# A change to a kernel

A Trainium2 kernel in raw Bass. Each change is traced through the code before it is run; then its result is given, and at the end why.

## The inputs

The reference program's inputs, by name, type and shape:

~~~text
x: float32 [100000, 64]
src: int32 [25000]
dst: int32 [25000]
edge_attr_3: float32 [25000, 3]
edge_weight: float32 [25000]
L0_gnn_w_proj: float32 [4, 64, 64]
L0_gnn_radial_score: float32 [4, 64]
L0_gnn_tangential_score: float32 [4, 64]
L0_gnn_radial_distance_scale: float32 []
L0_gnn_w_out: float32 [64, 64]
L1_gnn_nb_W: float32 [3, 64, 64]
L1_gnn_nb_b: float32 [3, 64]
L1_gnn_self_W: float32 [3, 64, 64]
L1_gnn_self_b: float32 [3, 64]
L1_gnn_att1_W: float32 [3, 128, 64]
L1_gnn_att1_b: float32 [3, 64]
L1_gnn_att2_W: float32 [3, 64, 1]
L1_gnn_att2_b: float32 [3, 1]
~~~

## The kernel

This version passes the check below. Parts that the changes do not touch are left out, as marked.

~~~python
from contextlib import ExitStack
import numpy as np
import concourse.bass as bass
from concourse import mybir
F32 = mybir.dt.float32
BF16 = mybir.dt.bfloat16
I32 = mybir.dt.int32
ALU = mybir.AluOpType
ACT = mybir.ActivationFunctionType
AX = mybir.AxisListType
ds = bass.ds
P = 128
N, F = 100000, 64
E = 25000
HEADS, LAYERS = 4, 3
H8 = 2 * HEADS
GAMMA, ZETA = -0.45, 1.05
LN_EPS = 1e-5
TE = 126
CARRY = TE
T = 200
HT = T // 2
SLOTS = T * TE
C = 4
NCH = T // C
RING = 5
DEEP = 24
ROWF = 2 * F + 1
GRP = 5
NG = T // GRP
EP_ = 125
PAIRS_IN = 2 * 16 * T // RING
ROWS_IN = PAIRS_IN + 16 * T // RING
SORT = 32768
SW = SORT // P
HALF = N // 2
OFFSET = 1 << 23
FLIP = -2147483648 + 32767
NOWHERE = 2.0e6
FAR = 1.0e6
T1 = 196
SL1 = T1 * P
RB1 = SL1 // 256
NC1 = T1 // C
USE_DST, USE_PUT, USE_POS = 0, 1, 2
LOW = -1.0e38
HUGE = 3.4028234663852886e38
HC = 8
KC = T // HC
SCAN = KC * TE
RW = 8
DCH = 96
DB = NCH
DA = DCH - DB
TAILP = (N - P * RW * DCH) // (2 * RW)
assert P * RW * DCH + 2 * RW * TAILP == N
def build(nc, a, out):
    ctx = ExitStack()
    with ctx:
        def sb(name, shape, dt=F32):
            return ctx.enter_context(nc.sbuf_tensor(name, shape, dt))
        def sem(name):
            return ctx.enter_context(nc.semaphore(name))
        def dram(name, shape, dt=F32):
            return nc.dram_tensor(name, shape, dt, kind="Internal").ap()
        def at(ap, offset, pattern):
            return bass.AP(tensor=ap.tensor, offset=offset, ap=pattern)
        key_d = dram("keys", (2, SORT))
        e_d = dram("edge_rows", (E, ROWF))
        dstf_d = dram("dst_float", (E, 1))
        NTROW = 128 + T * 128 + 128
        node_d = dram("tile_nodes", (2, NTROW))
        flag_d = dram("tile_flags", (2, 2, T))
# ... lines 74 to 84 left out
        S = regs[:, :].bitcast(BF16).rearrange("p (t e) -> p t e", e=P)
# ... lines 86 to 91 left out
        KA, KB = b1[:, 0:512], b1[:, 512:1024]
        NI = b1[:, 1024:1536].bitcast(I32)
        NF = b1[:, 1536:2048]
        EI = b1[:, 2048:2560].bitcast(I32)
        T1t, T2t = b1[:, 2560:3072], b1[:, 3072:3584]
        SG = b1[:, 4352:4368]
        PI = b1[:, 4368:4369].bitcast(I32)
        PB = b1[:, 4369:4376].bitcast(I32)
        TR = b1[0:HT, 4400:4400 + 512].bitcast(I32)
# ... lines 101 to 105 left out
        ND = ndf[:, 0:254].rearrange("r (q j) -> r q j", j=127)
# ... lines 107 to 109 left out
        NE = b1[0:HT, 9080:9080 + 252].rearrange("r (q j) -> r q j", j=126)
        NLt = b1[0:HT, 9600:9602]
        FUt = b1[0:HT, 9602:9604]
        NX = ndf[0:RB1, 254:512]
        NXr = b2[0:RB1, 2000:2258]
        EX, EXr = b2[0:RB1, 2300:2556], b2[0:RB1, 2600:2856]
        NP, EP = b2[0:RB1, 2900:3158], b2[0:RB1, 3200:3456]
        SC, SN = b2[0:RB1, 3500:3756], b2[0:RB1, 3800:4056]
        FULL = b2[0:RB1, 4060:4061]
        N48 = b2[0:RB1, 4061:4062]
        SMB = b2[0:RB1, 4100:4228].bitcast(BF16)
        PIX = [b2[0:RB1, 4300 + k * RB1:4300 + (k + 1) * RB1] for k in range(2)]
        PADT = b1[0:1, 9700:9828]
        INIT = b1[0:100, 10000:11000]
        node = [sb("node0", [P, T])]
        scat_i = [sb(f"scat_i{o}", [P, n_], I32) for o, n_ in enumerate((T, T1))]
        own_i = sb("own_i", [P, T1], I32)
        far_i = sb("far_i", [P, T1], I32)
# ... lines 128 to 131 left out
        G = sb("G", [P, 2, C, 2, F])
        XC = sb("XC", [P, 2, C, 2, F])
        SQ = sb("SQ", [P, 2, C, 2, F])
        VS = sb("VS", [P, 2, C, F])
        TS = sb("TS", [P, 2, C, F])
# ... lines 137 to 141 left out
        GR = regs[:, 0:DEEP * 8 * F].rearrange("p (r c d f) -> p r c d f", c=C, d=2, f=F)
        ROW = b2[:, 6000:6000 + 2 * C * ROWF].rearrange("p (b c f) -> p b c f", b=2, f=ROWF)
        DT = [regs[0:F + 1, k * GRP * P:(k + 1) * GRP * P] for k in range(2)]
        SE = sb("SE", [P, T, 2])
        Zs = [t_[:, :, :, :, :].rearrange("p b c d f -> p (b c d f)").rearrange("p (c h f) -> p c h f", c=C, f=F) for t_ in (G, XC)]
        ZTs = [SQ[:, :, :, :, :].rearrange("p b c d f -> p (b c d f)"), den[:, 1024:2048]]
        LGP = regs[:, 9480:9480 + T * H8]
        BT = den[:, 3200:4000].rearrange("p (t h) -> p t h", h=HEADS)
        NB = [den[:, k * 512:(k + 1) * 512].rearrange("p (t e) -> p t e", e=P) for k in range(2)]
        STg = [den[:, 2048 + k * 512:2560 + k * 512].rearrange("p (t e) -> p t e", e=P) for k in range(2)]
        IDS = den[0:64, 0:SCAN + 2]
        SQn = den[0:64, 0:SCAN]
        SAME = regs[0:64, 0:SCAN + 1]
        NEG = regs[0:64, 3160:3160 + SCAN + 1]
        SL = regs[0:64, 6320:6320 + SCAN]
        SP_ = regs[0:64, 9480:9480 + SCAN]
# ... lines 158 to 160 left out
        FLS = den[0:F, 4000:4400].rearrange("f (t k) -> f t k", k=2)
        AF, AB, BF_, BB = [den[0:F, k * 200:(k + 1) * 200] for k in range(4)]
        CF = den[0:F, 1024:1424].rearrange("f (k t) -> f k t", k=2)
        CT = den[0:HT, 1424:1680].rearrange("r (q f) -> r q f", f=F)
        FLB = [sb(f"FLB{o}", [F, 2, T]) for o in range(1)]
# ... lines 166 to 170 left out
        TAB = regs[:, 9500:9884].bitcast(BF16).rearrange("p (k j) -> p k j", k=3)
        four = lambda ap: ap.rearrange("p c d f -> p (c d) f")
        LR = [[regs[:, 6400 + b * 768 + n_ * 256:6656 + b * 768 + n_ * 256].rearrange("p (k f) -> p k f", f=F) for n_ in range(3)] for b in range(2)]
# ... lines 174 to 177 left out
        QI = [regs[:, 11880 + k * T1:11880 + (k + 1) * T1].bitcast(I32) for k in range(3)]
        far_r = regs[:, 12468:12468 + T1]
        ER = regs[0:RB1, 12670:12798].bitcast(BF16).rearrange("r (q j) -> r q j", q=2)
        FT = [den[:, b * 256:(b + 1) * 256] for b in range(2)]
        F12 = [den[:, 512 + b * 512:1024 + b * 512] for b in range(2)]
        HH = [den[:, 1536 + b * 256:1792 + b * 256] for b in range(2)]
        RB = [XC[:, b, 0:2].rearrange("p c d f -> p (c d f)").bitcast(BF16) for b in range(2)]
        OH = [SQ[:, b, 0:2].rearrange("p c d f -> p (c d f)").bitcast(BF16) for b in range(2)]
        PICK = [den[:, 1024 + k * 256:1280 + k * 256] for k in range(C)]
        Z = [den[:, 2048 + b * 256:2304 + b * 256].rearrange("p (k f) -> p k f", f=F) for b in range(2)]
        MR, PF, PB_, MT, DEGR = [den[0:RB1, 2560 + k * 256:2816 + k * 256] for k in range(5)]
        B1, B2, CARF, CARB = [den[0:1, 3840 + k * 100:3840 + k * 100 + RB1] for k in range(4)]
        X2 = den[0:1, 4240:4242]
        SUM = [G[:, b, 0:2].rearrange("p c d f -> p (c d) f") for b in range(2)]
# ... lines 192 to 198 left out
        farf = sb("farf", [P, T1])
        steps = sb("steps", [P, 256])
        row_of = sb("row_of", [P, 1])
        perm_i = [perm0, VAL1[:, :].bitcast(I32)]
        posv = VAL0[:, :]
        smr = sb("smr", [RB1, 257])
        SWAP = sb("SWAP", [P, P])
# ... lines 206 to 218 left out
        bank = [ctx.enter_context(nc.psum_tensor(f"bank{i}", [P, 512], F32)) for i in range(8)]
        s = {}
        def signal(name):
            if name not in s:
                s[name] = sem(name)
            return s[name]
# ... lines 225 to 239 left out
        def staged(n, stages):
            for i in range(n + max(lag for lag, _ in stages)):
                for lag, fn in stages:
                    if 0 <= i - lag < n:
                        fn(i - lag)
        def flat8(t_, b):
            return t_[:, b].rearrange("p c d f -> p (c d f)")
        def pair_major(t_):
            return t_[:, 0:T1].rearrange("p (c h q) -> p q h c", q=2, h=2)
        def by_pair(t_):
            return t_.rearrange("p (q h) f -> p q h f", h=2)
        def by_half(t_):
            return t_.rearrange("p (h q) f -> p q h f", h=2)
        def early(c):
            return isinstance(c, int) and c < 2
        def tiles(c, shift=0):
            return slice(c * C + shift, c * C + shift + C) if isinstance(c, int) else ds(c * C + shift, C)
        def one(c, k):
            return slice(c * C + k, c * C + k + 1) if isinstance(c, int) else ds(c * C + k, 1)
        def bc(ap, n):
            return ap.unsqueeze(len(ap.shape)).broadcast_to([*ap.shape, n])
        ctx.enter_context(nc.allow_non_contiguous_dma(reason="columns of flags, biases and ends of tiles"))
        block = ctx.enter_context(nc.Block())
        def dense_rows(ap, c):
            if isinstance(c, int):
                return ap[0:P * RW * DCH, :].rearrange("(p c r) f -> c p r f", c=DCH, r=RW)[c]
            return ap[0:P * RW * DCH, :].rearrange("(p c r) f -> c p r f", c=DCH, r=RW)[ds(c, 1)].rearrange("o p r f -> (o p) r f")
        def dense_tail(ap, u):
            return ap[P * RW * DCH:N, :].rearrange("(p u r) f -> u p r f", u=2, r=RW)[u]
        dBuf = list(zip(dX, dC, dQ))
        assert all(len(range(k, DA + 2, 3)) == (DA + 2) // 3 for k in range(3))
        RUN_A, RUN_B = ("da", 0, 0), ("da", DA + 2, (DA + 2) // 3)
        LOOP_A, LOOP_B = ("dl", 0, 0), ("dl", DB, DB // 2)
        def dense_stores(k):
            return len(range(k, DA + 2, 3))
        def dense_first(v, tag, c, k, n, j, buf):
            X_, C_, _ = buf[k]
            v.wait_ge(signal(f"{tag[0]}_in{k}"), (j + (tag[2] + 1)) * 16)
            v.tensor_reduce(dstat[0:n, k, 0], X_[0:n], AX.X, ALU.add)
            v.drain()
            v.scalar_tensor_tensor(C_[0:n], dstat[0:n, k, 0].unsqueeze(2).broadcast_to([n, RW, F]), -1.0 / F,
                                   X_[0:n], ALU.mult, ALU.add).then_inc(signal(f"{tag[0]}_cen"), 1)
        def dense_second(v, tag, c, k, n, buf):
            v.wait_ge(signal(f"{tag[0]}_sq"), c + (tag[1] + 1))
            v.tensor_reduce(dstat[0:n, k, 1], buf[k][2][0:n], AX.X, ALU.add).then_inc(signal(f"{tag[0]}_var"), 1)
        def dense_third(v, tag, c, k, n, buf):
            X_, C_, _ = buf[k]
            v.wait_ge(signal(f"{tag[0]}_std"), c + (tag[1] + 1))
            v.reciprocal(dstat[0:n, k, 2], dstat[0:n, k, 2])
            v.drain()
            v.scalar_tensor_tensor(C_[0:n], C_[0:n], 0.0,
                                   dstat[0:n, k, 2].unsqueeze(2).broadcast_to([n, RW, F]), ALU.max, ALU.mult)
            v.drain()
            v.tensor_tensor(X_[0:n], X_[0:n], C_[0:n], ALU.add).then_inc(signal(f"{tag[0]}_done"), 1)
        def dense_square(s_, tag, c, k, n, buf):
            s_.wait_ge(signal(f"{tag[0]}_cen"), c + (tag[1] + 1))
            s_.activation(buf[k][2][0:n], buf[k][1][0:n], ACT.Square).then_inc(signal(f"{tag[0]}_sq"), 1)
        def dense_root(s_, tag, c, k, n, buf):
            s_.wait_ge(signal(f"{tag[0]}_var"), c + (tag[1] + 1))
            s_.activation(dstat[0:n, k, 2], dstat[0:n, k, 1], ACT.Sqrt, bias=eps_c[0:n, :], scale=1.0 / F).then_inc(signal(f"{tag[0]}_std"), 1)
        def dense_sp(sp, tag, src, dst):
            t_ = tag
            def load(c, k, j):
                if j is not None:
                    sp.wait_ge(signal(f"{t_[0]}_out{k}"), (j + t_[2]) * 16)
                if isinstance(c, int) and c >= DA:
                    sp.dma_start(dX[k][0:TAILP], dense_tail(src, c - DA)).then_inc(signal(f"{t_[0]}_in{k}"), 16)
                else:
                    sp.dma_start(dX[k], dense_rows(src, c)).then_inc(signal(f"{t_[0]}_in{k}"), 16)
            def store(c, k):
                sp.wait_ge(signal(f"{t_[0]}_done"), c + (t_[1] + 1))
                if isinstance(c, int) and c >= DA:
                    sp.dma_start(dense_tail(dst, c - DA), dX[k][0:TAILP]).then_inc(signal(f"{t_[0]}_out{k}"), 16)
                else:
                    sp.dma_start(dense_rows(dst, c), dX[k]).then_inc(signal(f"{t_[0]}_out{k}"), 16)
            for c in range(3):
# ... lines 316 to 327 left out
        def dense_dve(v, tag):
            t_, parts = tag, lambda c: P if not isinstance(c, int) or c < DA else TAILP
            dense_first(v, t_, 0, 0, P, 0, dBuf)
            dense_first(v, t_, 1, 1, P, 0, dBuf)
# ... lines 332 to 345 left out
        def dense_act(s_, tag):
            t_, parts = tag, lambda c: P if not isinstance(c, int) or c < DA else TAILP
            dense_square(s_, t_, 0, 0, P, dBuf)
            turns = (DA - 1) // 3
            with s_.Fori(0, turns) as j:
                for k in range(3):
                    dense_square(s_, t_, j * 3 + k + 1, (k + 1) % 3, P, dBuf)
                    dense_root(s_, t_, j * 3 + k, k, P, dBuf)
            for c in range(3 * turns, DA + 2):
                if c + 1 < DA + 2:
                    dense_square(s_, t_, c + 1, (c + 1) % 3, parts(c + 1), dBuf)
                dense_root(s_, t_, c, c % 3, parts(c), dBuf)
        def pairs_sp(sp):
            for c in range(NCH + 1):
                if c < NCH:
                    b = c % 2
                    if c >= 2:
                        sp.wait_ge(signal(f"dl_out{b}"), 16 * (c // 2))
                    sp.dma_start(dBuf[b][0], dense_rows(a["x"], c + DA)).then_inc(signal(f"dl_in{b}"), 16)
                if c:
                    e, b = c - 1, (c - 1) % 2
                    sp.wait_ge(signal("g_row"), e + 1)
                    sp.dma_start(at(e_d, e * C * ROWF, [[T * ROWF, EP_], [1, C * ROWF]]),
                                 ROW[0:EP_, b].rearrange("p c f -> p (c f)")).then_inc(signal(f"e_out{b}"), 16)
                    sp.wait_ge(signal("dl_done"), e + 1)
                    sp.dma_start(dense_rows(x1_d, e + DA), dBuf[b][0]).then_inc(signal(f"dl_out{b}"), 16)
            for b in range(2):
                sp.wait_ge(signal(f"dl_out{b}"), 16 * (NCH // 2))
        def norm_dve(v, tag, c, b, dtag, buf, rows):
            flat = lambda t_: t_[:, b].rearrange("p c d f -> p (c d) f")
            v.tensor_reduce(stat[:, b, 0], rows, AX.X, ALU.add)
            v.drain()
            v.scalar_tensor_tensor(flat(XC), bc(stat[:, b, 0], F), -1.0 / F, rows, ALU.mult, ALU.add).then_inc(signal(f"{tag}_cen"), 1)
            if c:
                dense_third(v, dtag, c - 1, 1 - b, P, buf)
            v.wait_ge(signal(f"{tag}_sq"), c + 1)
            v.tensor_reduce(stat[:, b, 1], flat(SQ), AX.X, ALU.add).then_inc(signal(f"{tag}_var"), 1)
            dense_first(v, dtag, c, b, P, c // 2, buf)
            v.wait_ge(signal(f"{tag}_std"), c + 1)
            v.reciprocal(stat[:, b, 2], stat[:, b, 2])
            v.drain()
            v.scalar_tensor_tensor(flat(XC), flat(XC), 0.0, bc(stat[:, b, 2], F), ALU.max, ALU.mult)
            v.drain()
        def norm_act(s_, tag, c, b, dtag, buf):
            if c:
                dense_root(s_, dtag, c - 1, 1 - b, P, buf)
            s_.wait_ge(signal(f"{tag}_cen"), c + 1)
            s_.activation(SQ[:, b], XC[:, b], ACT.Square).then_inc(signal(f"{tag}_sq"), 1)
            s_.wait_ge(signal(f"{tag}_var"), c + 1)
            s_.activation(stat[:, b, 2], stat[:, b, 1], ACT.Sqrt, bias=eps_c[:, :], scale=1.0 / F).then_inc(signal(f"{tag}_std"), 1)
            dense_square(s_, dtag, c, b, P, buf)
        def pair_need(c):
            return (32 * C) * (c // RING + 1)
        def rows_need(q):
            return PAIRS_IN + (16 * GRP) * (q // RING + 1)
        def pairs(ap):
            return ap.rearrange("p c f -> p (c f)")
        def build_S_sp(sp, tag, o):
            def step(c, b, j):
                if not early(c):
                    sp.wait_ge(signal(f"{tag}_made{b}"), j)
                off = 128 + c * 512
                src = node_d[o:o + 1, off:off + 512] if isinstance(c, int) else node_d[o:o + 1, ds(off, 512)]
                sp.dma_start(NB[b].rearrange("p t e -> p (t e)"), src.broadcast_to([P, 512])).then_inc(signal(f"{tag}_ids{b}"), 16)
            pipelined(sp, [(0, step)])
        def build_S_dve(v, tag, o):
            def step(c, b, j):
                v.wait_ge(signal(f"{tag}_ids{b}"), (j + 1) * 16)
                v.tensor_tensor(S[:, tiles(c), :], NB[b], bc(node[o][:, tiles(c)], P), ALU.is_equal).then_inc(signal(f"{tag}_made{b}"), 1)
            pipelined(v, [(0, step)])
            v.drain()
            v.tensor_copy(SE[:, :, :], S[:, :, TE:])
            v.drain().then_inc(signal(f"{tag}_S"), 1)
        def carry_dve(v, tag, i=0):
            nl, fu = FLB[0][:, 0, :], FLB[0][:, 1, :]
            m = T - 1
            v.wait_ge(signal(f"{tag}_fl_c"), NCH * (i + 1))
            v.tensor_tensor(AF, nl, fu, ALU.mult)
            v.tensor_tensor(AB[:, 0:m], nl[:, 0:m], fu[:, 1:T], ALU.mult)
            v.tensor_tensor(BF_[:, 0:m], nl[:, 0:m], FLS[:, 0:m, 1], ALU.mult)
            v.tensor_tensor(BB[:, 0:m], nl[:, 0:m], FLS[:, 1:T, 0], ALU.mult)
            v.memset(CF[:, :, :], 0.0)
            v.drain()
            v.tensor_tensor_scan(CF[:, 0, 1:T], AF[:, 0:m], BF_[:, 0:m], 0.0, ALU.mult, ALU.add)
            v.tensor_tensor_scan(CF[:, 1, 0:m][:, ::-1], AB[:, 0:m][:, ::-1], BB[:, 0:m][:, ::-1], 0.0, ALU.mult, ALU.add)
            v.drain().then_inc(signal(f"{tag}_carry"), 1)
            v.wait_ge(signal(f"{tag}_carry_t"), i + 1)
            v.tensor_copy(CT.rearrange("r q f -> r (q f)"), bank[0][0:HT, 0:256]).then_inc(signal(f"{tag}_carry"), 1)
        def carry_pe(pe, tag, i=0):
            pe.wait_ge(signal(f"{tag}_carry"), 2 * i + 1)
            for q in range(4):
                ins = pe.transpose(bank[0][0:HT, q * F:(q + 1) * F], CF[:, q // 2, (q % 2) * HT:(q % 2 + 1) * HT], ident[0:F, 0:F])
            ins.then_inc(signal(f"{tag}_carry_t"), 1)
        def carry_sp(sp, tag, big, i=0):
            sp.wait_ge(signal(f"{tag}_carry"), 2 * i + 2)
            for q in range(4):
                sp.dma_start(big[CARRY + q // 2:CARRY + q // 2 + 1, (q % 2) * HT:(q % 2 + 1) * HT, :], CT[:, q, :]).then_inc(signal(f"{tag}_carried"), 16)
        def L0_sp(sp):
            for h in range(H8):
# ... lines 445 to 448 left out
                sp.dma_start(IDS[rows, SCAN + 1:SCAN + 2], at(node_d, 128 + KC * 128, [[KC * 128, HC], [1, 1]])).then_inc(signal("scan_ids"), 16)
            for n_ in range(2):
                sp.wait_ge(signal("ends_up"), n_ + 1)
                sp.dma_start(crow[0:1, 0:320], ccol[0:64, 0:5]).then_inc(signal("ends_row"), 16)
                sp.wait_ge(signal("carry_row"), n_ + 1)
                sp.dma_start(ccol[0:64, 5:7], carr[0:1, 0:128]).then_inc(signal("carry_col"), 16)
            sp.dma_start(FLB[0][:, :, :], at(flag_d, 0, [[0, F], [1, 2 * T]])).then_inc(signal("flags"), 16)
            sp.wait_ge(signal("alpha_out"), 4)
            build_S_sp(sp, "s0", 0)
            carry_sp(sp, "m", big1)
        def L0_pool(g, top):
            def step(c, b, j):
                g.wait_ge(signal("n_rows"), c + 1)
                g.sem_inc(signal("turn"), 1)
                for k in range(C):
                    g.indirect_dma_start(x1_d, bass.IndirectOffsetOnAxis(ap=idx_s[:, b, k:k + 1], axis=0), G[:, b, k, 0, :], None,
                                         bounds_check=top, oob_is_err=False).then_inc(signal(f"n_out{b}"), 16)
            pipelined(g, [(0, step)])
            for b in range(2):
                g.wait_ge(signal(f"n_out{b}"), 16 * C * (NCH // 2))
            g.sem_inc(signal("x1_fixed"), 1)
        def segment_ends(v, data, op0, op1, first, mask):
            v.tensor_tensor_scan(SP_, mask[:, 0:SCAN], data, first, op0, op1)
            v.tensor_tensor_scan(SQn[:, ::-1], mask[:, 1:SCAN + 1][:, ::-1], data[:, ::-1], first, op0, op1)
            v.drain()
            v.tensor_copy(ccol[0:64, 0:1], SP_[:, SCAN - 1:SCAN])
            v.tensor_copy(ccol[0:64, 1:2], SQn[:, 0:1]).then_inc(signal("ends_up"), 1)
        def row_carry(v, n_, is_max):
            R = crow[0:1, 0:320].rearrange("o (q k) -> o q k", k=5)
            last, frst, lp, ln_, full = [R[:, :, k] for k in range(5)]
            m = 63
            A_, B_ = carr[0:1, 128:192], carr[0:1, 192:256]
            A2_, B2_ = carr[0:1, 256:320], carr[0:1, 320:384]
            O = carr[0:1, 0:128].rearrange("o (q k) -> o q k", k=2)
            first = LOW if is_max else 0.0
            v.wait_ge(signal("ends_row"), 16 * (n_ + 1))
            v.memset(O, first)
            v.tensor_tensor(A_[:, 0:m], lp[:, 1:64], full[:, 0:m], ALU.mult)
            v.tensor_tensor(A2_[:, 0:m], ln_[:, 0:m], full[:, 1:64], ALU.mult)
            if is_max:
# ... lines 489 to 495 left out
                op0, op1 = ALU.add, ALU.max
            else:
                v.tensor_tensor(B_[:, 0:m], lp[:, 1:64], last[:, 0:m], ALU.mult)
                v.tensor_tensor(B2_[:, 0:m], ln_[:, 0:m], frst[:, 1:64], ALU.mult)
# ... lines 500 to 503 left out
            v.drain().then_inc(signal("carry_row"), 1)
            v.wait_ge(signal("carry_col"), 16 * (n_ + 1))
        def L0_dve(v):
            v.wait_ge(signal("e_in"), 16 * 3)
            for c in range(NCH):
                b = c % 2
                v.wait_ge(signal(f"ring{c % RING}"), pair_need(c))
                rows = GR[:, c % DEEP]
                norm_dve(v, "g", c, b, LOOP_A, dBuf, rows.rearrange("p c d f -> p (c d) f"))
# ... lines 513 to 555 left out
            for q in range(4):
                n_ = min(8, KC - 8 * q)
                v.wait_ge(signal("sm_back"), q + 1)
                B = bank[4 + q % 2][0:TE, 0:n_ * 64].rearrange("p (k r h c) -> p k r h c", r=2, h=HEADS, c=HC)
# ... lines 560 to 567 left out
            def weigh(c, b, j):
                if not early(c):
                    v.wait_ge(signal("m_tp"), c - 1)
                v.tensor_tensor(Zs[b], big1[:, tiles(c), :].unsqueeze(2).broadcast_to([P, C, HEADS, F]),
                                bc(BT[:, tiles(c), :], F), ALU.mult).then_inc(signal("m_z"), 1)
# ... lines 573 to 575 left out
            def guard(c, b, j):
                v.wait_ge(signal("n_sum"), c + 1)
                x_ = bank[b][:, 0:C * F]
                hi, lo = pairs(VS[:, b]), SQ[:, b].rearrange("p c d f -> p (c d f)")[:, 0:C * F]
                v.tensor_scalar(hi, x_, 0.0, HUGE, ALU.max, ALU.min)
                v.tensor_scalar(lo, x_, 0.0, -HUGE, ALU.min, ALU.max)
                v.drain()
                v.tensor_tensor(hi, hi, lo, ALU.add).then_inc(signal("n_safe"), 1)
            def renew(c, b, j):
                v.wait_ge(signal("n_proj"), c + 1)
                if not early(c):
                    v.wait_ge(signal(f"n_out{b}"), j * (16 * C))
                v.tensor_tensor(G[:, b, :, 0, :], bank[4 + b][:, 0:C * F].rearrange("p (c f) -> p c f", f=F), big2[:, tiles(c), :], ALU.add)
                v.tensor_copy(idx_s[:, b, :], scat_i[0][:, tiles(c)])
                v.drain().then_inc(signal("n_rows"), 1)
            pipelined(v, [(0, guard), (2, renew)])
        def L0_act(s_):
# ... lines 593 to 597 left out
            def rows_t(q):
                b = q % 2
                s_.wait_ge(signal("d_tp"), q + 1)
                if q >= 2:
                    s_.wait_ge(signal("d_lg"), q - 1)
                s_.activation(DT[b][:, 0:3 * P], bank[2 * b][0:F + 1, 0:3 * P], ACT.Copy)
                s_.activation(DT[b][:, 3 * P:5 * P], bank[2 * b + 1][0:F + 1, 0:2 * P], ACT.Copy).then_inc(signal("d_ev"), 1)
            def logits(q):
                s_.wait_ge(signal("d_lg"), q + 1)
                s_.activation(LGPk[:, q % GRP * GRP:(q % GRP + 1) * GRP, :, q // GRP],
                              bank[4 + q % 2][:, 0:GRP * H8].rearrange("p (k h) -> p k h", h=H8), ACT.Copy).then_inc(signal("lg_ready"), 1)
            LGPk = LGP.rearrange("p (k h c) -> p k h c", k=KC, h=H8)
            staged(NG, [(0, rows_t), (1, logits)])
            SLk = SL.rearrange("q (k e) -> q k e", e=TE)
            for q in range(7):
                n_ = min(4, KC - 4 * q)
                s_.wait_ge(signal("sm_t"), q + 1)
                s_.activation(SLk[:, 4 * q:4 * q + n_, :], bank[q % 2][0:64, 0:n_ * P].rearrange("q (k e) -> q k e", e=P)[:, :, 0:TE], ACT.Copy).then_inc(signal("sm_in"), 1)
            s_.wait_ge(signal("sm_sub"), 1)
            s_.activation(SL, SL, ACT.Exp).then_inc(signal("sm_exp"), 1)
            def out_t(c, b, j):
                s_.wait_ge(signal("m_tp"), c + 1)
                s_.activation(ZTs[b][:, 0:512], bank[2 * b][:, :], ACT.Copy)
                s_.activation(ZTs[b][:, 512:1024], bank[2 * b + 1][:, :], ACT.Copy).then_inc(signal("m_ev"), 1)
            def out_v(c, b, j):
                s_.wait_ge(signal("m_mm"), c + 1)
                s_.activation(pairs(VS[:, b]), bank[4 + b][:, 0:C * F], ACT.Copy, scale=1.0 / HEADS).then_inc(signal("m_v"), 1)
                s_.activation(big1[:, tiles(c), :], bank[4 + b][:, 0:C * F].rearrange("p (c f) -> p c f", f=F), ACT.Copy, scale=1.0 / HEADS)
            pipelined(s_, [(0, out_t), (1, out_v), (2, lambda c, b, j: ends_act(s_, "m", c, b, j))])
            def widen(c, b, j):
                if not early(c):
                    s_.wait_ge(signal("n_sum"), c - 1)
                    s_.sem_inc(signal("turn"), 1)
                s_.activation(STg[b], S[:, tiles(c), :], ACT.Copy).then_inc(signal("n_st"), 1)
            def out_g(c, b, j):
                s_.wait_ge(signal("n_tp"), c + 1)
                s_.activation(pairs(TS[:, b]), bank[2 + b][:, 0:C * F], ACT.Copy).then_inc(signal("n_gt"), 1)
            s_.wait_ge(signal("m_carry_t"), 1)
            pipelined(s_, [(0, widen), (1, out_g)])
        def ends_act(s_, tag, c, b, j, base=0):
            s_.wait_ge(signal(f"{tag}_fl"), c + (base + 1))
            s_.sem_inc(signal("turn"), 1)
            s_.activation(FLS[:, tiles(c), :], bank[6 + b][0:F, 0:2 * C].rearrange("f (c k) -> f c k", k=2), ACT.Copy).then_inc(signal(f"{tag}_fl_c"), 1)
        def ends_pe(pe, tag, ready, c, b, j, base=0, base2=0):
            pe.wait_ge(signal(ready), c + (base + 1))
            if not early(c):
                pe.wait_ge(signal(f"{tag}_fl_c"), c + (base2 - 1))
            pe.sem_inc(signal("turn"), 1)
            for k in range(C):
                ins = pe.matmul(bank[6 + b][0:F, 2 * k:2 * k + 2], VS[:, b, k, :], SE[:, one(c, k), :].rearrange("p o k -> p (o k)"), start=True, stop=True)
            ins.then_inc(signal(f"{tag}_fl"), 1)
        def L0_pe(pe):
            def turn(q):
                b = q % 2
                pe.wait_ge(signal(f"ring{q % RING}"), rows_need(q))
                if q >= 2:
                    pe.wait_ge(signal("d_ev"), q - 1)
                for k in range(GRP):
                    ins = pe.transpose(bank[2 * b + k // 3][0:F + 1, (k % 3) * P:(k % 3 + 1) * P], big[:, q * GRP + k, 0:F + 1], ident[:, :])
                ins.then_inc(signal("d_tp"), 1)
            def score(q):
                b = q % 2
                pe.wait_ge(signal("d_ev"), q + 1)
                if q >= 2:
                    pe.wait_ge(signal("lg_ready"), q - 1)
                for k in range(GRP):
                    ins = pe.matmul(bank[4 + b][:, k * H8:(k + 1) * H8], DT[b][:, k * P:(k + 1) * P], A2[0:F + 1, :], start=True, stop=True)
                ins.then_inc(signal("d_lg"), 1)
# ... lines 666 to 685 left out
            def turn_z(c, b, j):
                pe.wait_ge(signal("m_z"), c + 1)
                for q in range(2):
                    for k in range(C):
                        ins = pe.transpose(bank[2 * b + q][:, k * P:(k + 1) * P], Zs[b][:, k, 2 * q:2 * q + 2, :].rearrange("p h f -> p (h f)"), ident[:, :])
                ins.then_inc(signal("m_tp"), 1)
            def project(c, b, j):
                pe.wait_ge(signal("m_ev"), c + 1)
                for k in range(C):
                    for q in range(2):
                        ins = pe.matmul(bank[4 + b][:, k * F:(k + 1) * F], ZTs[b][:, q * 512 + k * P:q * 512 + (k + 1) * P], wm[:, q, :],
                                        start=(q == 0), stop=(q == 1))
                ins.then_inc(signal("m_mm"), 1)
# ... lines 699 to 701 left out
            def total(c, b, j):
                pe.wait_ge(signal("n_st"), c + 1)
                for k in range(C):
                    ins = pe.matmul(bank[b][:, k * F:(k + 1) * F], STg[b][:, k, :], big1[:, one(c, k), :].rearrange("p o f -> p (o f)"), start=True, stop=True)
                ins.then_inc(signal("n_sum"), 1)
            def turn_g(c, b, j):
                pe.wait_ge(signal("n_safe"), c + 1)
                for q in range(C // 2):
                    ins = pe.transpose(bank[2 + b][:, q * P:(q + 1) * P], pairs(VS[:, b, 2 * q:2 * q + 2, :]), ident[:, :])
                ins.then_inc(signal("n_tp"), 1)
            def out_proj(c, b, j):
                pe.wait_ge(signal("n_gt"), c + 1)
                if not early(c):
                    pe.wait_ge(signal("n_rows"), c - 1)
                for q in range(C // 2):
                    ins = pe.matmul(bank[4 + b][:, q * P:(q + 1) * P], pairs(TS[:, b, 2 * q:2 * q + 2, :]), wo[:, :], start=True, stop=True)
                ins.then_inc(signal("n_proj"), 1)
            pe.wait_ge(signal("m_carried"), 16 * 4)
            pipelined(pe, [(0, total), (1, turn_g), (2, out_proj)])
        def order1_tiles_sp(sp):
            sp.wait_ge(signal("decoded1"), 1)
            sp.dma_start(at(same_d, 0, [[256, RB1], [1, 256]]), SMB).then_inc(signal("flags1"), 16)
            sp.dma_start(cross_d, smr[48:49, 256:257]).then_inc(signal("flags1"), 16)
        def ring_need(use, i):
            k = i % RING
            return ROWS_IN + (16 * C) * (use * len(range(k, NC1, RING)) + i // RING + 1)
        def ahead(g, use, order, issue):
            for i, c in enumerate(order):
                landed = signal(f"ring{i % RING}")
                if i >= RING:
                    g.wait_ge(landed, ring_need(use, i - RING))
                for u in range(C * c, C * c + C):
                    issue(u).then_inc(landed, 16)
        def ahead_done(eng, use):
            for k in range(RING):
                eng.wait_ge(signal(f"ring{k}"), ROWS_IN + (16 * C) * ((use + 1) * len(range(k, NC1, RING))))
        FORWARD, REVERSED = list(range(NC1)), list(range(NC1))[::-1]
        def order_of(l):
            return REVERSED if l else FORWARD
        def half_need(b, l, i):
            return 16 * (l * len(range(b, NC1, 2)) + i // 2 + 1)
        def L1_pool(g, top):
            ahead(g, USE_POS, FORWARD, lambda u: g.indirect_dma_start(
                DCc[:, u:u + 1], None, pos_d, bass.IndirectOffsetOnAxis(ap=far_i[:, u:u + 1], axis=0), bounds_check=top, oob_is_err=False))
            ahead_done(g, USE_POS)
            g.sem_inc(signal("pos_in"), 1)
            for c in range(NC1):
# ... lines 749 to 751 left out
                for k in range(C):
                    for d, ix in enumerate((own_i, far_i)):
                        grp, u = d * C + k, tile_of(c, k)
                        g.indirect_dma_start(G[:, b, grp // 2, grp % 2, :], None, x1_d, bass.IndirectOffsetOnAxis(ap=ix[:, u:u + 1], axis=0),
                                             bounds_check=top, oob_is_err=False).then_inc(signal(f"h_in{b}"), 16)
            g.wait_ge(signal("pos_split"), 1)
            for c in range(NC1):
# ... lines 759 to 765 left out
            for c in range(NC1):
                b = c % 2
                g.wait_ge(signal("q2_fin"), c + 1)
                for k in range(C):
                    u = tile_of(c, k)
                    g.indirect_dma_start(out, bass.IndirectOffsetOnAxis(ap=scat_i[1][:, u:u + 1], axis=0), SUM[b][:, k, :], None,
                                         bounds_check=top, oob_is_err=False).then_inc(signal(f"f_out{b}"), 16)
            for b in range(2):
                g.wait_ge(signal(f"f_out{b}"), 16 * C * len(range(b, NC1, 2)))
        def sums_of(ap, c):
            return ap[C * P * c:C * P * (c + 1), :].rearrange("(k e) f -> e k f", e=P)
        def tile_of(c, grp):
            return C * c + 2 * (grp % 2) + grp // 2
        def L1_sp(sp):
# ... lines 780 to 810 left out
            for l in range(LAYERS):
                def spread(c, l=l):
                    b = c % 2
                    if l or c >= 2:
                        sp.wait_ge(signal("o_hot"), l * NC1 + c - 1)
                    sp.dma_start(RB[b], row_d[:, C * P * c:C * P * (c + 1)].broadcast_to([P, C * P])).then_inc(signal(f"o_ids{b}"), 16)
                def store(c, l=l):
                    sp.wait_ge(signal("q_out"), l * NC1 + c + 1)
                    sp.dma_start(sums_of(xt_d[l], c), TS[:, c % 2]).then_inc(signal(f"q_stored{c % 2}"), 16)
                def load(c):
                    b = c % 3
                    if c >= 3:
                        sp.wait_ge(signal("q2_fin"), c - 2)
                    sp.dma_start(LR[b][0].rearrange("p k f -> p (k f)"), base_d[c]).then_inc(signal(f"q2_ld{b}"), 16)
                    for n_ in range(2):
                        sp.dma_start(LR[b][1 + n_], sums_of(xt_d[n_], c)).then_inc(signal(f"q2_ld{b}"), 16)
                if l < 2:
                    staged(NC1, [(0, spread), (5, store)])
                    for b in range(2):
                        sp.wait_ge(signal(f"q_stored{b}"), 16 * len(range(b, NC1, 2)) * (l + 1))
                    sp.sem_inc(signal("table"), 1)
                else:
                    for b in range(2):
                        sp.wait_ge(signal(f"h_stored{b}"), 16 * len(range(b, NC1, 2)))
                    staged(NC1, [(0, spread), (2, load)])
        def L1_dve(v):
# ... lines 837 to 883 left out
            for l in range(LAYERS):
                rowsum_dve(v, l)
                aggregate_dve(v, l)
                if l < 2:
                    v.wait_ge(signal("s_bt"), NC1 * (l + 1))
                    for c in REVERSED:
                        lo, hi = 2 * P * c, 2 * P * (c + 1)
                        v.drain()
                        v.tensor_tensor_scan(ownT[:, lo:hi][:, ::-1], sameB[:, lo + 1:hi + 1][:, ::-1], ownT[:, lo:hi][:, ::-1],
                                             ownT[:, hi:hi + 1] if c < NC1 - 1 else 0.0, ALU.mult, ALU.max).then_inc(signal("h_own"), 1)
        def rowsum_dve(v, l):
            v.wait_ge(signal("r_sig"), l + 1)
# ... lines 896 to 899 left out
            def both(i0, i1):
                v.tensor_tensor_scan(PF, smr[:, 0:256], MT, i0, ALU.mult, ALU.add)
                v.tensor_tensor_scan(PB_[:, ::-1], smr[:, 1:257][:, ::-1], MT[:, ::-1], i1, ALU.mult, ALU.add)
                return v.drain()
# ... lines 904 to 948 left out
        def aggregate_dve(v, l):
            def hot(c):
                v.wait_ge(signal(f"o_ids{c % 2}"), half_need(c % 2, l, c))
                if c >= 2:
                    v.wait_ge(signal("o_mm"), l * NC1 + c - 1)
                v.tensor_scalar(OH[c % 2], RB[c % 2], row_of[:, 0:1], None, ALU.is_equal).then_inc(signal("o_hot"), 1)
# ... lines 955 to 967 left out
            def scan(c):
                lo, hi = 2 * P * c, 2 * P * (c + 1)
                if c:
                    v.wait_ge(signal("s_scan"), l * NC1 + c)
                v.wait_ge(signal("z_t"), l * NC1 + c + 1)
                v.tensor_tensor_scan(ownT[:, lo:hi], sameB[:, lo:hi], bank[c % 2][:, 0:256], ownT[:, lo - 1:lo] if c else 0.0, ALU.mult, ALU.add).then_inc(signal("s_scan"), 1)
                if c == NC1 - 1:
                    v.drain().then_inc(signal("s_last"), 1)
                    v.wait_ge(signal("s_swap"), l + 1)
                    v.scalar_tensor_tensor(ownT[:, hi - 1:hi], bank[6][:, 480:481], crossB[:, 0:1], ownT[:, hi - 1:hi], ALU.mult, ALU.add)
                    v.drain().then_inc(signal("s_last"), 1)
            def final(c):
                b, d = c % 2, c % 3
                v.wait_ge(signal(f"q2_ld{d}"), 48 * (c // 3 + 1))
                v.tensor_tensor(LR[d][1], LR[d][1], LR[d][2], ALU.add)
                v.wait_ge(signal("s_bt"), l * NC1 + c + 1)
                if c >= 2:
                    v.wait_ge(signal(f"f_out{b}"), 16 * C * (c // 2))
                v.tensor_tensor(SUM[b], bank[6 + b][:, 0:256].rearrange("p (k f) -> p k f", f=F), LR[d][0], ALU.add)
                v.drain()
                v.tensor_tensor(by_pair(SUM[b]), by_pair(SUM[b]), by_half(LR[d][1]), ALU.add).then_inc(signal("q2_fin"), 1)
# ... lines 989 to 993 left out
                def fill(i, l=l, order=order):
                    c, b = order[i], i % 2
                    if l == 0:
                        norm_act(s_, "h", c, b, LOOP_B, bBuf)
                        s_.wait_ge(signal("h_xc"), c + 1)
                        s_.activation(far[:, C * c:C * c + C, :].rearrange("p k f -> p (k f)"), flat8(XC, b)[:, 256:512], ACT.Copy).then_inc(signal("h_cc"), 1)
                    s_.wait_ge(signal("h_t"), l * NC1 + i + 1)
                    if l == 0:
                        s_.activation(ownT[:, 256 * c:256 * c + 256], bank[b][:, 0:256], ACT.Copy)
                    s_.activation(FT[b], bank[b][:, 256:512], ACT.Copy).then_inc(signal("h_e1"), 1)
                def e2(i, l=l):
                    b = i % 2
                    s_.wait_ge(signal("h_m1"), l * NC1 + i + 1)
                    s_.activation(F12[b][:, 0:256], bank[2 + b][:, 0:256], ACT.Relu, bias=bias1[:, 0, l:l + 1])
                    s_.activation(F12[b][:, 256:512], bank[2 + b][:, 256:512], ACT.Relu, bias=bias1[:, 1, l:l + 1]).then_inc(signal("h_e2"), 1)
                def e3(i, l=l):
                    b = i % 2
                    s_.wait_ge(signal("h_m2"), l * NC1 + i + 1)
                    if l or i >= 2:
                        s_.wait_ge(signal("h_m3"), l * NC1 + i - 1)
                    s_.activation(HH[b], bank[4 + b][:, 0:256], ACT.Relu, bias=bias2[:, l:l + 1]).then_inc(signal("h_e3"), 1)
# ... lines 1015 to 1024 left out
                def rows(c, l=l):
                    b = c % 2
                    s_.wait_ge(signal("s_bt"), l * NC1 + c + 1)
                    if l or c >= 2:
                        s_.wait_ge(signal(f"q_stored{b}"), half_need(b, l, c) - 16)
                    s_.activation(by_half(TS[:, b]), by_pair(bank[6 + b][:, 0:256].rearrange("p (k f) -> p k f", f=F)), ACT.Copy).then_inc(signal("q_out"), 1)
                if l < 2:
                    staged(NC1, [(0, rows)])
        def L1_pe(pe):
# ... lines 1034 to 1038 left out
            for l in range(LAYERS):
                order = order_of(l)
                def turn(i, l=l, order=order):
# ... lines 1042 to 1048 left out
                    else:
                        pe.wait_ge(signal(f"ring{i % RING}"), ring_need(USE_POS + l, i))
                        for q in range(2):
                            ins = pe.transpose(bank[b][:, (2 + q) * P:(3 + q) * P], far[:, C * c + 2 * q:C * c + 2 * q + 2, :].rearrange("p h f -> p (h f)"), ident[:, :])
                    ins.then_inc(signal("h_t"), 1)
                def m1(i, l=l, order=order):
                    c, b = order[i], i % 2
                    pe.wait_ge(signal("h_e1"), l * NC1 + i + 1)
                    if l:
                        pe.wait_ge(signal("h_own"), (l - 1) * NC1 + i + 1)
                    if l or i >= 2:
                        pe.wait_ge(signal("h_e2"), l * NC1 + i - 1)
                    pe.matmul(bank[2 + b][:, 0:256], wb[:, 0, l, :], ownT[:, 256 * c:256 * c + 256], start=True, stop=True)
                    pe.matmul(bank[2 + b][:, 256:512], wb[:, 1, l, :], FT[b], start=True, stop=True).then_inc(signal("h_m1"), 1)
                def m2(i, l=l):
                    b = i % 2
                    pe.wait_ge(signal("h_e2"), l * NC1 + i + 1)
                    if l or i >= 2:
                        pe.wait_ge(signal("h_e3"), l * NC1 + i - 1)
                    pe.matmul(bank[4 + b][:, 0:256], at1[:, 0, l, :], F12[b][:, 0:256], start=True, stop=False)
                    pe.matmul(bank[4 + b][:, 0:256], at1[:, 1, l, :], F12[b][:, 256:512], start=False, stop=True).then_inc(signal("h_m2"), 1)
                def m3(i, l=l, order=order):
                    c = order[i]
                    pe.wait_ge(signal("h_e3"), l * NC1 + i + 1)
                    pe.matmul(bank[6][0:RB1, 0:256], at2[:, l, 48 - c:48 - c + RB1], HH[i % 2], start=(i == 0), stop=(i == NC1 - 1)).then_inc(signal("h_m3"), 1)
# ... lines 1074 to 1086 left out
                def bring(c, l=l):
                    b = c % 2
                    pe.wait_ge(signal("o_hot"), l * NC1 + c + 1)
                    if c >= 2:
                        pe.wait_ge(signal("o_val"), l * NC1 + c - 1)
                    for k in range(C):
                        for part in range(3):
                            ins = pe.matmul(bank[2 + 2 * b + k // 2][:, (k % 2) * 256:(k % 2) * 256 + 256], OH[b][0:RB1 + 1, k * P:(k + 1) * P],
                                            TAB[0:RB1 + 1, part, :], start=(part == 0), stop=(part == 2))
                    ins.then_inc(signal("o_mm"), 1)
                def turn_z(c, l=l):
                    b = c % 2
                    pe.wait_ge(signal("z_done"), l * NC1 + c + 1)
                    if c >= 2:
                        pe.wait_ge(signal("s_scan"), l * NC1 + c - 1)
                    for q in range(2):
                        ins = pe.transpose(bank[b][:, q * P:(q + 1) * P], Z[b][:, 2 * q:2 * q + 2, :].rearrange("p h f -> p (h f)"), ident[:, :])
                    ins.then_inc(signal("z_t"), 1)
# ... lines 1105 to 1120 left out
        def _(sp):
# ... lines 1122 to 1143 left out
            sp.wait_ge(signal("floats_made"), 1)
            sp.dma_start(dstf_d[0:full * SW, :].rearrange("(p j) w -> p (j w)", j=SW), NF[0:full, 0:SW]).then_inc(signal("tables_out"), 16)
            sp.dma_start(dstf_d[full * SW:E, :].rearrange("(p j) w -> p (j w)", p=1), NF[full:full + 1, 0:part]).then_inc(signal("tables_out"), 16)
            sp.dma_start(pos_d.rearrange("(p j) w -> p (j w)", p=100), INIT).then_inc(signal("tables_out"), 16)
            sp.wait_ge(signal("sorted"), 1)
# ... lines 1149 to 1168 left out
        def _(v):
# ... lines 1170 to 1209 left out
            def exchange(cur, oth, d):
                x = cur.rearrange("p (g t d) -> p g t d", t=2, d=d)
                y = oth.rearrange("p (g t d) -> p g t d", t=2, d=d)
                v.drain()
                v.tensor_tensor(y[:, :, 0, :], x[:, :, 0, :], x[:, :, 1, :], ALU.min)
                v.tensor_tensor(y[:, :, 1, :], x[:, :, 0, :], x[:, :, 1, :], ALU.max)
                return oth, cur
# ... lines 1217 to 1304 left out
            v.wait_ge(signal("tiles_turned"), 2)
            halves = lambda b_: b_[:, 0:T1].rearrange("p (q h c) -> p q h c", q=2, h=2)
            v.tensor_scalar(pair_major(own_i), halves(bank[5]), float(N - 1), None, ALU.min)
            v.tensor_copy(pair_major(scat_i[1]), halves(bank[3]))
            v.tensor_copy(pair_major(perm_i[1]), halves(bank[4]))
            flags = [bank[5][0:1, 200 + k * RB1:200 + (k + 1) * RB1] for k in range(3)]
            v.tensor_copy(link[:, :], flags[0])
# ... lines 1312 to 1333 left out
        def _(s_):
            s_.wait_ge(signal("scores_t"), 1)
            s_.activation(wT, bank[6][0:F, :], ACT.Copy).then_inc(signal("scores_c"), 1)
            s_.wait_ge(signal("scores_t"), 2)
            s_.activation(A2[0:F, :], bank[7][0:F, 0:H8], ACT.Copy).then_inc(signal("scores_c"), 1)
            L0_act(s_)
            L1_act(s_)
        @block.tensor
        def _(pe):
# ... lines 1343 to 1363 left out
            for o_, t_, r_ in ((bank[3][0:RB1, 0:258], NX, NXr), (bank[4][0:RB1, 0:256], EX, EXr)):
                pe.matmul(o_, PIX[0], t_, start=True, stop=False)
                ins = pe.matmul(o_, PIX[1], r_, start=False, stop=True)
            ins.then_inc(signal("laid1"), 1)
            pe.wait_ge(signal("decoded"), 1)
            for n_, t_ in enumerate((NTt, SIt, Et)):
                for h in range(2):
                    ins = pe.transpose(bank[n_][:, h * HT:(h + 1) * HT], t_[:, h, :], ident[0:HT, 0:HT])
            ins.then_inc(signal("tiles_turned"), 1)
            pe.wait_ge(signal("decoded1"), 1)
            for n_, t_ in enumerate((SC, EP, NP[:, 1:257])):
                for q in range(2):
                    pe.transpose(bank[3 + n_][:, q * RB1:(q + 1) * RB1], t_[:, q * P:(q + 1) * P], ident[0:RB1, 0:RB1])
            for n_, t_ in enumerate((smr[:, 0:1], FULL, smr[:, 256:257])):
                ins = pe.matmul(bank[5][0:1, 200 + n_ * RB1:200 + (n_ + 1) * RB1], t_, ident[0:RB1, 0:RB1], start=True, stop=True)
            ins.then_inc(signal("tiles_turned"), 1)
            L0_pe(pe)
            L1_pe(pe)
        @block.gpsimd
        def _(g):
            top = g.to_reg(N - 1)
            for o in range(2):
                g.iota(EI[:, o * SW:(o + 1) * SW], [[1, SW]], base=0, channel_multiplier=SW)
            g.iota(PI, [[0, 1]], base=0, channel_multiplier=1)
            g.iota(posn, [[P, T1]], base=0, channel_multiplier=1)
            g.iota(stepn, [[1, 256]], base=0, channel_multiplier=0)
            g.memset(ident[:, :], 0.0)
            g.memset(SWAP[:, :], 0.0)
            for k in range(2):
                g.memset(PIX[k], 0.0)
            g.drain()
            g.tensor_copy(posv, posn)
            g.tensor_copy(steps[:, :], stepn)
            g.affine_select(ident[:, :], ident[:, :], [[-1, P]], ALU.not_equal, 1.0, base=0, channel_multiplier=1)
            g.affine_select(SWAP[:, 0:F], SWAP[:, 0:F], [[-1, F]], ALU.not_equal, 1.0, base=-F, channel_multiplier=1)
            g.affine_select(SWAP[:, F:P], SWAP[:, F:P], [[-1, F]], ALU.not_equal, 1.0, base=0, channel_multiplier=1)
            g.affine_select(PIX[0][:, 0:49], PIX[0][:, 0:49], [[-1, 49]], ALU.not_equal, 1.0, base=0, channel_multiplier=1)
            g.affine_select(PIX[1], PIX[1], [[1, RB1]], ALU.not_equal, 1.0, base=-146, channel_multiplier=1)
            g.drain().then_inc(signal("iotas"), 1)
            g.wait_ge(signal("e_in"), 16 * 3)
            for c in range(NCH):
                landed = signal(f"ring{c % RING}")
                if c >= RING:
                    g.wait_ge(landed, pair_need(c - RING))
                if c >= DEEP:
                    g.wait_ge(signal("g_row"), c - DEEP + 1)
                for k in range(C):
                    for d in range(2):
                        g.indirect_dma_start(GR[:, c % DEEP, k, d, :], None, a["x"],
                                             bass.IndirectOffsetOnAxis(ap=by_e[d][:, c * C + k:c * C + k + 1], axis=0),
                                             bounds_check=top, oob_is_err=False).then_inc(landed, 16)
            g.wait_ge(signal("indices_ready"), 1)
            g.wait_ge(signal("tables_out"), 16 * 3)
            g.wait_ge(signal("nodes_out"), 16 * 5)
            g.wait_ge(signal("flags1"), 32)
            for b in range(2):
                g.wait_ge(signal(f"e_out{b}"), 16 * (NCH // 2))
            for q in range(NG):
                landed = signal(f"ring{q % RING}")
                if q >= RING:
                    g.wait_ge(landed, rows_need(q - RING))
                for t in range(q * GRP, (q + 1) * GRP):
                    g.indirect_dma_start(big[:, t, :], None, e_d, bass.IndirectOffsetOnAxis(ap=perm0[:, t:t + 1], axis=0),
                                         bounds_check=top, oob_is_err=False).then_inc(landed, 16)
            for k in range(RING):
                g.wait_ge(signal(f"ring{k}"), ROWS_IN)
            ahead(g, USE_DST, FORWARD, lambda u: g.indirect_dma_start(
                farf[:, u:u + 1], None, dstf_d, bass.IndirectOffsetOnAxis(ap=perm_i[1][:, u:u + 1], axis=0), bounds_check=top, oob_is_err=False))
            ahead(g, USE_PUT, FORWARD, lambda u: g.indirect_dma_start(
                pos_d, bass.IndirectOffsetOnAxis(ap=scat_i[1][:, u:u + 1], axis=0), posv[:, u:u + 1], None, bounds_check=top, oob_is_err=False))
            ahead_done(g, USE_PUT)
            g.tensor_copy(far_i[:, :], farf[:, :])
            g.drain()
            L0_pool(g, top)
            L1_pool(g, top)
mid_side, end_side = [], []
_INS = ["x", "src", "dst", "edge_weight", "L0_gnn_w_proj", "L0_gnn_radial_score", "L0_gnn_tangential_score",
        "L0_gnn_radial_distance_scale", "L0_gnn_w_out", "L1_gnn_nb_W", "L1_gnn_nb_b", "L1_gnn_self_W",
        "L1_gnn_self_b", "L1_gnn_att1_W", "L1_gnn_att1_b", "L1_gnn_att2_W", "L1_gnn_att2_b"]
def kernel(**inputs):
    import concourse.bacc as bacc
    from concourse.bass_utils import run_bass_kernel_spmd
    nc = bacc.Bacc("TRN2", target_bir_lowering=False, num_devices=1)
    arrays, a = {}, {}
    for name in _INS:
        value = np.ascontiguousarray(inputs[name])
        if value.ndim == 0:
            value = value.reshape(1)
        arrays["in_" + name] = value
        a[name] = nc.dram_tensor("in_" + name, value.shape, mybir.dt.from_np(value.dtype), kind="ExternalInput").ap()
    out = nc.dram_tensor("out_0", (N, F), F32, kind="ExternalOutput").ap()
    del mid_side[:], end_side[:]
    build(nc, a, out)
    r = run_bass_kernel_spmd(nc, [arrays], core_ids=[0])
    return r.results[0]["out_0"]
~~~

## The check

Each version is built for the chip and then run in the instruction-level simulator with its race detector on. The run must end, and the outputs must be finite and agree with the reference within bounds. A version can fail by a data race, a semaphore race, a deadlock, NaN or inf, wrong values, a read of memory that it has not written, or a refusal by the build. The simulator fills memory that was never written with NaN and refuses most reads of bytes that still belong to an earlier tile. The race detector takes semaphore waits and drains, with what follows from them, as order. Queue order serves between TensorE's matmuls and transposes, except in the row-tile case below; on another engine it does not order a compute instruction's write after an earlier compute instruction's read, whatever the distance. It also counts as data races, when nothing orders them, two engines on one PSUM bank and 32-partition quadrant, reads included; two matmuls from different row tiles of one tiling mode into one bank and quadrant; and two Pool instructions in which different Q7 cores both read or both write the same 16 partitions, the cores being counted from each operand's start partition. A wait on an engine's compute instruction covers its earlier compute instructions. Most reads of SBUF or PSUM bytes last written under another tensor's name are refused, padding included.

## Change 1, to the kernel above

~~~diff
--- before.py
+++ after.py
@@ -31,6 +31,7 @@
 EP_ = 125
 PAIRS_IN = 2 * 16 * T // RING
 ROWS_IN = PAIRS_IN + 16 * T // RING
+FIRST = 49
 SORT = 32768
 SW = SORT // P
 HALF = N // 2
@@ -396,8 +397,10 @@
             dense_square(s_, dtag, c, b, P, buf)
         def pair_need(c):
             return (32 * C) * (c // RING + 1)
+        def first_in(k, n_=FIRST):
+            return PAIRS_IN + (16 * C) * len(range(k, n_, RING))
         def rows_need(q):
-            return PAIRS_IN + (16 * GRP) * (q // RING + 1)
+            return first_in(q % RING) + (16 * GRP) * (q // RING + 1)
         def pairs(ap):
             return ap.rearrange("p c f -> p (c f)")
         def build_S_sp(sp, tag, o):
@@ -1414,6 +1417,19 @@
                                              bounds_check=top, oob_is_err=False).then_inc(landed, 16)
             g.wait_ge(signal("indices_ready"), 1)
             g.wait_ge(signal("tables_out"), 16 * 3)
+            def fetch_dst(c0, c1):
+                for c in range(c0, c1):
+                    landed = signal(f"ring{c % RING}")
+                    if c - c0 >= RING:
+                        g.wait_ge(landed, first_in(c % RING, c - RING + 1) if c0 == 0 else ring_need(USE_DST, c - RING))
+                    for u in range(C * c, C * c + C):
+                        g.indirect_dma_start(farf[:, u:u + 1], None, dstf_d, bass.IndirectOffsetOnAxis(ap=perm_i[1][:, u:u + 1], axis=0),
+                                             bounds_check=top, oob_is_err=False).then_inc(landed, 16)
+            for k in range(RING):
+                g.wait_ge(signal(f"ring{k}"), PAIRS_IN)
+            fetch_dst(0, FIRST)
+            for k in range(RING):
+                g.wait_ge(signal(f"ring{k}"), first_in(k))
             g.wait_ge(signal("nodes_out"), 16 * 5)
             g.wait_ge(signal("flags1"), 32)
             for b in range(2):
@@ -1427,8 +1443,6 @@
                                          bounds_check=top, oob_is_err=False).then_inc(landed, 16)
             for k in range(RING):
                 g.wait_ge(signal(f"ring{k}"), ROWS_IN)
-            ahead(g, USE_DST, FORWARD, lambda u: g.indirect_dma_start(
-                farf[:, u:u + 1], None, dstf_d, bass.IndirectOffsetOnAxis(ap=perm_i[1][:, u:u + 1], axis=0), bounds_check=top, oob_is_err=False))
             ahead(g, USE_PUT, FORWARD, lambda u: g.indirect_dma_start(
                 pos_d, bass.IndirectOffsetOnAxis(ap=scat_i[1][:, u:u + 1], axis=0), posv[:, u:u + 1], None, bounds_check=top, oob_is_err=False))
             ahead_done(g, USE_PUT)
~~~

### Trace

1. The diff in order.
   - A constant `FIRST = 49` is added.
   - A helper `first_in(k, n_)` counts the ring semaphore after the pair gathers plus the destination gathers.
   - `rows_need(q)` is rebased from `PAIRS_IN` to `first_in(q % RING)`. Pool and PE both use it.
   - The Pool stream gains `fetch_dst`, a wait for `PAIRS_IN` on five rings, the call `fetch_dst(0, FIRST)`, and a wait for `first_in(k)`. These touch `farf`, `dstf_d`, `perm_i[1]` and ring0..ring4.
   - The old `ahead(g, USE_DST, ...)` after the row gathers is deleted. The wait `g.wait_ge(signal(f"ring{k}"), ROWS_IN)` in front of it stays as it was.

2. Constants. `NC1 = T1 // C = 49`, so `FIRST` covers every chunk of the destination fetch. `PAIRS_IN = 2*16*200//5 = 1280`. There are 50 pair chunks, 10 per ring, at 8 DMAs each: 10*128 = 1280, which agrees. `ROWS_IN = 1280 + 640 = 1920`. The `len(range(k, 49, 5))` term is 10 for k = 0..3 and 9 for k = 4. So `first_in` is 1280 + 640 = 1920 for k = 0..3 and 1280 + 576 = 1856 for k = 4.

3. Can the new fetch disturb the DVE waits on the pair gathers? DVE waits `pair_need(c)`, and for c = 45..49 that is 128*10 = 1280. Pool runs `g.wait_ge(signal(f"ring{k}"), PAIRS_IN)` on all five rings before its first fetch. All pair increments have landed by then, and no fetch increment can fill a value at or below 1280. This closes.

4. Throttle inside `fetch_dst(0, 49)`.
   - Chunks 0..4 issue at once, taking each ring to 1344.
   - Chunk 5 waits `first_in(0, 1)` = 1280 + 64 = 1344, exactly chunk 0 done.
   - Chunk 9 waits `first_in(4, 5)`, where `range(4, 5, 5)` has one member: 1344.
   - Chunk 25 waits `first_in(0, 21)`, five members: 1280 + 320 = 1600, reached after chunks 0, 5, 10, 15, 20.
   - Chunk 48, ring3, waits `first_in(3, 44)`, nine members (3..43): 1856.
   
   The closing waits of 1920 or 1856 then cover everything. The `ring_need(USE_DST, ...)` branch is never taken because `c0 == 0`.

5. Operands of the moved read. `dstf_d` is written by two DMAs incrementing `tables_out`, and the wait for `16 * 3` stands before the fetch. `perm_i[1]` is written by `v.tensor_copy(pair_major(perm_i[1]), halves(bank[4]))`. The printed wait before the fetch is `indices_ready`, whose increment lies in left-out lines, so its place after this copy is unseen. The waits now skipped, `nodes_out`, `flags1` and `e_out`, are not printed as carrying that copy. `farf` is its own tensor, and its `tensor_copy` into `far_i` still comes later. Nothing printed makes this a fault.

6. Row gathers. For q = 0, ring0: `rows_need(0)` = 1920 + 80 = 2000, and the base is 1920, so five DMAs reach it exactly. For q = 4, ring4: 1856 + 80 = 1936. For q = 20, ring0: 1920 + 80*5 = 2320. For q = 35, ring0: 1920 + 640 = 2560. For q = 39, ring4: 1856 + 640 = 2496. The last Pool throttle is at q = 39, which waits `rows_need(34)` = 1856 + 560 = 2416. Groups 35..39 are therefore still unconfirmed when the loop ends.

7. What confirms groups 35..39 on Pool? The retained lines are `for k in range(RING): g.wait_ge(signal(f"ring{k}"), ROWS_IN)`, with `ROWS_IN` = 1920. In the old order 1920 was 1280 + 640, exactly the end of the rows. Now ring0..ring3 stood at 1920 before any row was issued. Ring4 needs 64 beyond 1856, passed with group 4. The wait is empty for the last five groups.

8. What follows on the same semaphores? `ahead(g, USE_PUT, ...)` issues chunks 0..4 with no wait, because `if i >= RING` is false. Each adds 4 * 16 = 64 to its ring. Ring0 thus has group 35 (2480 to 2560, 80 counts) and put chunk 0 (64 counts) in flight together.
   PE reads with `pe.wait_ge(signal(f"ring{q % RING}"), rows_need(q))`, value 2560 for q = 35. Counts from the rows and from the puts can satisfy it together, so PE can transpose `big[:, q * GRP + k, 0:F + 1]` before its rows land. The Trainium skill's DMA page warns of this: two DMAs in flight that share one semaphore let a wait pass on the later one's completions, and DMAs on one queue are not ordered in completion.

9. Does any other wait close it? Between the row loop and the put only the empty wait stands. `g.wait_ge(landed, ring_need(USE_PUT, 0))` at put chunk 5 is 1920 + 64*11 = 2624 = 2560 + 64, a full total on ring0, but comes after chunks 0..4 were issued. PE's `d_tp` and `d_ev` chain does not hold Pool back. Rings 1 to 4 repeat the pattern with groups 36..39.

10. Later totals. Ring0 after the puts: 2560 + 640 = 3200, and `ahead_done` for `USE_PUT` asks 1920 + 64*20 = 3200. Ring4: 2496 + 576 = 3072, asked 1920 + 64*18 = 3072. No deadlock and no wrong base for the position stage.

11. Weighing. The pair boundary, fetch throttle and later totals close. The fault is the stale `ROWS_IN` barrier: the PE waits for groups 35..39 can be met by put increments, in program structure regardless of timing. The unordered read of `big` is its consequence and would appear as a data race if the checker named that side first. With the race detector on, the forecast is a semaphore race on the ring semaphores.

Verdict before the run: it fails with a semaphore race (chance of passing: 4 in 100).

### Result

The version failed with a semaphore race.

~~~text
SemaphoreRace: PE (I-12129) waits for semaphore $172 ring0 >= 2560, which can be met by Pool (I-19129) (incremented it to 2496), Pool (I-19130) (incremented it to 2512), Pool (I-19131) (incremented it to 2528), Pool (I-19132) (incremented it to 2544), Pool (I-19133) (incremented it to 2560) and also by Pool (I-19129) (incremented it to 2496), Pool (I-19130) (incremented it to 2512), Pool (I-19131) (incremented it to 2528), Pool (I-19132) (incremented it to 2544), Pool (I-19133) (incremented it to 2560), Pool (I-19163) (incremented it to 2576), Pool (I-19164) (incremented it to 2592), Pool (I-19165) (incremented it to 2608), Pool (I-19166) (incremented it to 2624), Pool (I-19184) (incremented it to 2640), Pool (I-19185) (incremented it to 2656), Pool (I-19186) (incremented it to 2672), Pool (I-19187) (incremented it to 2688), Pool (I-19209) (incremented it to 2704), Pool (I-19210) (increm
~~~

## Trying a fix

Steps 7 and 8 found it: the message's `ring0 >= 2560` is PE's `rows_need(35)`; 2496 to 2560 are group 35, 2576 to 2624 put chunk 0, later ones further puts, then the text is cut. Pool's stale `ROWS_IN` wait must ask each ring's full row total.

~~~diff
--- before.py
+++ after.py
@@ -1443,5 +1443,5 @@
                                          bounds_check=top, oob_is_err=False).then_inc(landed, 16)
             for k in range(RING):
-                g.wait_ge(signal(f"ring{k}"), ROWS_IN)
+                g.wait_ge(signal(f"ring{k}"), rows_need(NG - RING + k))
             ahead(g, USE_PUT, FORWARD, lambda u: g.indirect_dma_start(
                 pos_d, bass.IndirectOffsetOnAxis(ap=scat_i[1][:, u:u + 1], axis=0), posv[:, u:u + 1], None, bounds_check=top, oob_is_err=False))
~~~

`rows_need(35)` to `rows_need(39)` are 2560 on ring0 to ring3 and 2496 on ring4, exactly what has been issued, so the wait can end and every put increment follows the counted rows. The later bases already agree. The remaining risk is a second fault: the moved fetch reads `perm_i[1]` after `indices_ready`, whose increment is left out, though it likely follows that copy. No storage is added. Chance of passing: 88 in 100.

The patched version passed the check.

The run confirms that the moved fetch stands once the barrier asks `rows_need(35)` to `rows_need(39)`; the patched version was not run on a chip. The patch cures the fault: Pool now issues no put before the last five row groups have landed. It gives up no part of the change, and it only restores the order that the barrier gave before. That `indices_ready` follows the copy into `perm_i[1]` stays a reading of left-out lines, marked as likely.

## Why change 1 failed

The deciding rule is the one the Trainium skill's DMA page states: two DMAs in flight that share one semaphore let a wait pass before the first has landed. Before the change, 1280 + 640 = 1920 was the true end of the rows, so the barrier protected these lines.

On a chip, a mix of row counts and put counts could release PE onto unlanded rows of `big`. The version was not run on a chip, but that page supports harm.

The trace in hindsight. The forecast was right, and steps 7 and 8 decided it. The counts in steps 6, 9 and 10 hold when recounted. Step 5 rested on left-out lines for whether `indices_ready` follows the copy into `perm_i[1]`. The patched version keeps the early fetch and passes, so that doubt is settled for the simulator only. No second fault showed.

To carry over. When a batch of DMAs is moved ahead of another on shared counting semaphores, recompute every absolute wait after it, including barriers the diff leaves untouched, and check that each barrier between two batches asks the full count reached when the earlier batch has landed, unless something else orders the later batch after it. Exceeding the count before the batch is not enough: on ring4 the stale 1920 exceeds 1856 and is still met with group 4.
